# A change to a kernel

A Trainium2 kernel in raw Bass. Each change is traced through the code before it is run; then its result is given, and at the end why.

## The inputs

From the reference program:

~~~python
kernel_name = 'mk_dlrm_tower_d1_rec_r8_26dd7d'
~~~

The reference program's inputs, by name, type and shape:

~~~text
r_dense_features: float32 [512, 128]
ids: int32 [512, 26]
tbl_0: float32 [1250, 128]
tbl_1: float32 [1250, 128]
tbl_2: float32 [12500, 128]
tbl_3: float32 [1000, 128]
tbl_4: float32 [1000, 128]
tbl_5: float32 [1250, 128]
tbl_6: float32 [125000, 128]
tbl_7: float32 [1250, 128]
tbl_8: float32 [1000, 128]
tbl_9: float32 [1250, 128]
tbl_10: float32 [1000, 128]
tbl_11: float32 [1000, 128]
tbl_12: float32 [1250, 128]
tbl_13: float32 [12500, 128]
tbl_14: float32 [1000, 128]
tbl_15: float32 [1250, 128]
tbl_16: float32 [12500, 128]
tbl_17: float32 [1000, 128]
tbl_18: float32 [12500, 128]
tbl_19: float32 [1000, 128]
tbl_20: float32 [1000, 128]
tbl_21: float32 [12500, 128]
tbl_22: float32 [12500, 128]
tbl_23: float32 [12500, 128]
tbl_24: float32 [1000, 128]
tbl_25: float32 [1000, 128]
W_top1: float32 [607, 512]
b_top1: float32 [512]
W_top2: float32 [512, 256]
b_top2: float32 [256]
W_top3: float32 [256, 1]
~~~

## The kernel

This version passes the check below.

~~~python
from contextlib import ExitStack
import numpy as np
import concourse.bass as bass
from concourse import mybir
ALU = mybir.AluOpType
ACT = mybir.ActivationFunctionType
F32 = mybir.dt.float32
F32R = mybir.dt.float32r
BF16 = mybir.dt.bfloat16
I32 = mybir.dt.int32
I16 = mybir.dt.int16
P = 128
B = 512
D = 128
F = 26
N = F + 1
NPAD = 32
RUN = 4
TILES = B // P
BANK = 512
H1, H2 = 512, 256
M1, M2 = H1 // P, H2 // P
ONEHOT_TABLES = [4, 10, 11, 17, 19, 20, 24, 25, 3, 0, 8, 14]
VP = 125
CHUNKS = [8] * 9 + [10] + [8] * 2
CH = max(CHUNKS)
SIZES = sorted(set(CHUNKS))
FIRST_COLUMN = {c: sum(x + 1 for x in SIZES if x < c) for c in SIZES}
ROW_COLUMNS = sum(c + 1 for c in SIZES)
UNITS = [[0], [1, 2], [3, 4], [5, 6], [7, 8], [9], [10, 11]]
UNIT_OF = [u for u, members in enumerate(UNITS) for _ in members]
COMPARED = [CHUNKS[members[0]] - 1 for members in UNITS]
BEFORE_UNIT = [sum(COMPARED[:u]) for u in range(len(UNITS))]
UNIT_RING = 2
IDROW_RING = 3
SLOTS = max(CHUNKS[members[0]] * len(members) for members in UNITS)
assert sum(UNITS, []) == list(range(len(CHUNKS))) and all(len({CHUNKS[h] for h in m}) == 1 for m in UNITS)
LOW_BEFORE = []
_owed = []
for _u, _members in enumerate(UNITS):
    _end = COMPARED[_u]
    _places = {_c: [(h, half) for h in _owed] for half, _c in enumerate((3, 4))}
    for _c, half in ((4 if _u == 1 else _end, 0), (_end, 1)):
        _places[_c] = _places.get(_c, []) + [(_members[0], half)]
    LOW_BEFORE.append(_places)
    _owed = _members[1:]
LOW_AT_END = [(h, half) for h in _owed for half in range(2)]
VP_A = VP // 16 * 16
NOH = len(ONEHOT_TABLES)
TABLE_RING = 4
WORK_RING = 2
ROWS_RING = 2
COLUMNS = [[(0, B)]] * (NOH - 1) + [[(0, P), (P, B)]]
PIECES = NOH + 1
GATHERED = [f for f in range(F) if f not in ONEHOT_TABLES]
SOURCES = [f + 1 for f in GATHERED]
GROUP_SIZES = [4, 4, 3, 3]
GROUP_STARTS = [sum(GROUP_SIZES[:i]) for i in range(len(GROUP_SIZES))]
GROUPS = [(t, SOURCES[i:i + k]) for t in range(TILES) for i, k in zip(GROUP_STARTS, GROUP_SIZES)]
assert sum(GROUP_SIZES) == len(SOURCES)
AFTER_LOOKUP = [[], [], [], [0], [1], [2], [3], [4], [5], [6, 7], [8], []]
IN_GRAM = [9]
IN_GAP = []
BEFORE_GRAM = [[], [], []]
AFTER_LAYER2 = [[10, 11, 12], [13, 14, 15], []]
ORDER = sum(AFTER_LOOKUP, []) + IN_GRAM + IN_GAP
for _t in range(TILES - 1):
    ORDER += BEFORE_GRAM[_t] + AFTER_LAYER2[_t]
assert ORDER == list(range(len(GROUPS)))
GROUPS_UP_TO = [sum(t <= tile for t, _ in GROUPS) for tile in range(TILES)]
WARM_UP = 13
HIGH, LOW = PARTS = range(2)
def rounded(h, half):
    return h + 1 + (half if h == 0 else 1)
TRI = 3
TRIANGLE = []
_at = 0
for _i in range(0, N, TRI):
    TRIANGLE.append((_i, N - 1 - _i, _at))
    _at += TRI * (N - 1 - _i)
ZC = -(-_at // P)
ZUSED = _at
FIRST_COPIES = sum(at < P for _, _, at in TRIANGLE)
FIRST_ROWS = FIRST_COPIES * TRI
BY_VECTOR = len(TRIANGLE) - 2
def runs(features):
    out = []
    for slot, n in enumerate(features):
        if out and out[-1][1] + out[-1][2] == n:
            out[-1][2] += 1
        else:
            out.append([slot, n, 1])
    return out
def packed_w1(w1):
    first_row = [D + sum(N - 1 - a for a in range(i)) for i in range(N)]
    packed = np.zeros((ZC * P, H1), w1.dtype)
    for i, length, at in TRIANGLE:
        for u in range(TRI):
            left = N - 1 - (i + u)
            packed[at + u * length:at + u * length + left] = w1[first_row[i + u]:first_row[i + u] + left]
    chunks = list(packed.reshape(ZC, P, H1)) + [w1[0:D], w1[w1.shape[0] - D:]]
    return np.ascontiguousarray(np.stack(chunks, axis=1))
def build(nc, dense_by_column, ids, ids_by_table, tables, w1, w2, columns, identity, out):
    with ExitStack() as ctx:
        def sb(name, shape, dt):
            return ctx.enter_context(nc.sbuf_tensor(name, shape, dt))
        def sem(name):
            return ctx.enter_context(nc.semaphore(name))
        ident_sb = sb("ident_sb", [P, P], F32)
        row_id = sb("row_id", [P, ROW_COLUMNS], F32)
        distance = sb("distance", [VP, 2, B], F32)
        first_abs = sb("first_abs", [P, 1], F32)
        ident = ident_sb[:, :]
        zeros = sb("zeros", [P, BANK], BF16)
        ids_sb = sb("ids_sb", [P, TILES, F], I32)
        dense_sb = sb("dense_sb", [D, B], F32)
        rows_sb = sb("rows_sb", [P, ROWS_RING, len(GATHERED), D], F32)
        xt = sb("xt", [P, B // RUN, N, RUN], F32)
        table_sb = sb("table_sb", [P, TABLE_RING, CH * D], F32)
        parts_sb = [sb(f"part{i}_sb", [VP, WORK_RING, CH * D], F32R) for i in PARTS]
        idrow = sb("idrow", [P, IDROW_RING, 2, B], I16)
        onehot = sb("onehot", [VP, UNIT_RING, SLOTS, B], F32R)
        zz = table_sb[:, 0, 0:(N + 1) * NPAD].rearrange("p (m n) -> p m n", n=NPAD)
        z = table_sb[:, 1, 0:ZC * P]
        zt = table_sb[:, 1, ZC * P:3 * ZC * P].rearrange("p (t c b) -> p t c b", t=2, c=ZC)
        h1 = table_sb[:, 2, 0:2 * H1].rearrange("p (t m b) -> p t m b", t=2, m=M1)
        h2 = table_sb[:, 3, 0:TILES * H2].rearrange("p (t m b) -> p t m b", t=TILES, m=M2)
        w1_sb = sb("w1_sb", [P, ZC + 2, H1], F32)
        w1d = sb("w1d", [P, H1], F32)
        w2_sb = sb("w2_sb", [P, M1, H2], F32)
        columns_sb = sb("columns_sb", [P, M1 + 2 * M2], F32)
        b1_sb = columns_sb[:, 0:M1]
        b2_sb = columns_sb[:, M1:M1 + M2]
        w3_sb = columns_sb[:, M1 + M2:M1 + 2 * M2]
        y_sb = sb("y_sb", [P, P], F32)
        def bank(name, banks=1):
            return ctx.enter_context(nc.psum_tensor(name, [P, banks, BANK], F32))
        ps_a = bank("ps_a", 2)
        ps_rows = bank("ps_rows", 2)
        ps_gram = bank("ps_gram", 2)
        ps_z = bank("ps_z")
        ps_h2 = bank("ps_h2")
        SPB = NPAD // 2
        ids_landed = sem("ids_landed")
        ident_landed = sem("ident_landed")
        row_id_ready = sem("row_id_ready")
        dense_landed = sem("dense_landed")
        w1_landed = sem("w1_landed")
        layers_landed = sem("layers_landed")
        idrow_landed = [sem(f"idrow_landed{i}") for i in range(IDROW_RING)]
        table_landed = [sem(f"table_landed{i}") for i in range(TABLE_RING)]
        group_landed = [sem(f"group_landed{g}") for g in range(len(GROUPS))]
        zeros_ready = sem("zeros_ready")
        gram_zeroed = sem("gram_zeroed")
        w1d_summed = sem("w1d_summed")
        onehot_ready = sem("onehot_ready")
        last_onehot_ready = sem("last_onehot_ready")
        dense_copied = sem("dense_copied")
        distance_ready = sem("distance_ready")
        part_ready = [sem(f"part{i}_ready") for i in PARTS]
        lookup_done = sem("lookup_done")
        lookup_copied = sem("lookup_copied")
        group_turned = sem("group_turned")
        group_copied = sem("group_copied")
        gram_done = sem("gram_done")
        blocks_turned = sem("blocks_turned")
        first_chunk_packed = sem("first_chunk_packed")
        triangle_packed = sem("triangle_packed")
        z_turned = sem("z_turned")
        z_copied = sem("z_copied")
        h1_done = sem("h1_done")
        h1_low_ready = sem("h1_low_ready")
        h1_high_ready = sem("h1_high_ready")
        h2_done = sem("h2_done")
        h2_ready = sem("h2_ready")
        y_done = sem("y_done")
        y_copied = sem("y_copied")
        stored = sem("stored")
        def unit_onehot(u, c):
            members = UNITS[u]
            chunks = CHUNKS[members[0]]
            slots = onehot[:, u % UNIT_RING, 0:len(members) * chunks, :]
            return slots.rearrange("p (i c) b -> p i c b", c=chunks)[:, :, c, :]
        def diagonal(i, length):
            flat, step = zz[:, :, :].rearrange("p m n -> p (m n)"), NPAD + 1
            first = i * step + 1
            return flat[:, first:first + TRI * step].rearrange("p (r l) -> p r l", r=TRI)[:, :, 0:length]
        def z_bank(t, c):
            return ps_rows[:, 0, :] if t == TILES - 1 and c == 0 else ps_z[:, 0, :]
        def h2_block(t, m):
            return ps_rows[:, 1, 0:P] if t == TILES - 1 and m == M2 - 1 else ps_h2[:, 0, m * P:(m + 1) * P]
        def y_row(t):
            return ps_h2[NPAD * t:NPAD * t + 1, 0, H2:H2 + P]
        def load_ids(queue, u):
            first, n = UNITS[u][0], len(UNITS[u])
            queue.dma_start(idrow[:, u % IDROW_RING, 0:n, :], ids_by_table[:, first:first + n, :]) \
                 .then_inc(idrow_landed[u % IDROW_RING], 16)
        def load_first_table(queue, a, b):
            n = CHUNKS[0] * D
            rows = tables[ONEHOT_TABLES[0]].rearrange("(p c) d -> p (c d)", c=CHUNKS[0])
            queue.dma_start(table_sb[a:b, 0, 0:n], rows[a:b, :]).then_inc(table_landed[0], 16)
        block = ctx.enter_context(nc.Block())
        @block.sync
        def _(sp):
            def load_table(h):
                s, f = h % TABLE_RING, ONEHOT_TABLES[h]
                u = UNIT_OF[h]
                if h == UNITS[u][0]:
                    if u >= IDROW_RING:
                        sp.wait_ge(onehot_ready, BEFORE_UNIT[u - IDROW_RING] + COMPARED[u - IDROW_RING])
                        sp.wait_ge(distance_ready, u - IDROW_RING + 1)
                    load_ids(sp, u)
                if h >= TABLE_RING:
                    sp.wait_ge(part_ready[LOW], 2 * (h - TABLE_RING + 1))
                n = CHUNKS[h] * D
                rows = tables[f].rearrange("(p c) d -> p (c d)", c=CHUNKS[h])
                sp.dma_start(table_sb[0:VP_A, s, 0:n], rows[0:VP_A, :]).then_inc(table_landed[s], 16)
                sp.dma_start(table_sb[VP_A:VP, s, 0:n], rows[VP_A:VP, :]).then_inc(table_landed[s], 16)
            sp.dma_start(ids_sb[:, :, :], ids).then_inc(ids_landed, 16)
            load_first_table(sp, 0, VP_A)
            sp.wait_ge(idrow_landed[0], 16)
            for h in range(1, TABLE_RING):
                load_table(h)
            sp.dma_start(dense_sb[:, :], dense_by_column).then_inc(dense_landed, 16)
            sp.dma_start(ident_sb[:, :], identity).then_inc(ident_landed, 16)
            for h in range(TABLE_RING, NOH):
                load_table(h)
            sp.dma_start(w1_sb[:, :, :], w1).then_inc(w1_landed, 16)
            sp.dma_start(w2_sb[:, :, :], w2).then_inc(layers_landed, 16)
            sp.dma_start(columns_sb[:, :], columns).then_inc(layers_landed, 16)
            sp.wait_ge(y_copied, TILES)
            sp.dma_start(out.rearrange("(t p) o -> t (o p)", p=P), y_sb[0:P:NPAD, :]).then_inc(stored, 16)
            sp.wait_ge(stored, 16)
        @block.gpsimd
        def _(pool):
            for c in SIZES:
                first = FIRST_COLUMN[c]
                pool.iota(row_id[:, first:first + c], [[1, c]], base=0, channel_multiplier=c,
                          allow_small_or_imprecise_dtypes=True).then_inc(row_id_ready, 1)
                pool.iota(row_id[:, first + c:first + c + 1], [[1, 1]], base=1 - c, channel_multiplier=-c,
                          allow_small_or_imprecise_dtypes=True).then_inc(row_id_ready, 1)
            pool.wait_ge(ids_landed, 16)
            for g, (t, features) in enumerate(GROUPS):
                if t >= ROWS_RING and t != GROUPS[g - 1][0]:
                    pool.wait_ge(group_turned, GROUPS_UP_TO[t - ROWS_RING])
                for n in features:
                    f = n - 1
                    pool.indirect_dma_start(
                        rows_sb[:, t % ROWS_RING, GATHERED.index(f), :], None, tables[f],
                        bass.IndirectOffsetOnAxis(ids_sb[:, t, f:f + 1], 0),
                    ).then_inc(group_landed[g], 16)
        @block.tensor
        def _(pe):
            def lookup(h, piece=0):
                w, chunks, u = h % WORK_RING, CHUNKS[h], UNIT_OF[h]
                member = h - UNITS[u][0]
                a, b = COLUMNS[h][piece]
                if h + piece >= 2:
                    pe.wait_ge(lookup_copied, h + piece - 1)
                for half in range(2):
                    for part in PARTS:
                        if part == HIGH:
                            pe.wait_ge(part_ready[HIGH], rounded(h, half))
                        else:
                            pe.wait_ge(part_ready[LOW], 2 * h + 1 + half)
                        for c in range(half * chunks // 2, (half + 1) * chunks // 2):
                            if part == HIGH and c < chunks - 1:
                                pe.wait_ge(onehot_ready, BEFORE_UNIT[u] + c + 1)
                            elif part == HIGH:
                                pe.wait_ge(last_onehot_ready, u + 1)
                            last = pe.matmul(ps_a[:, (h + piece) % 2, a:b], parts_sb[part][:, w, c * D:(c + 1) * D],
                                             unit_onehot(u, c)[:, member, a:b], start=(part == HIGH and c == 0),
                                             stop=(part == LOW and c == chunks - 1))
                last.then_inc(lookup_done, 1)
            def turn_group(g):
                t, features = GROUPS[g]
                if g >= 2:
                    pe.wait_ge(group_copied, g - 1)
                if g == 0:
                    pe.wait_ge(ident_landed, 16)
                pe.wait_ge(group_landed[g], 16 * len(features))
                for slot, n in enumerate(features):
                    last = pe.transpose(ps_rows[:, g % 2, slot * P:(slot + 1) * P],
                                        rows_sb[:, t % ROWS_RING, GATHERED.index(n - 1), :], ident)
                last.then_inc(group_turned, 1)
            def gram(t, half):
                if half == 0:
                    pe.wait_ge(group_copied, GROUPS_UP_TO[t])
                    pe.wait_ge(lookup_copied, PIECES if t else NOH)
                    if t == 0:
                        pe.wait_ge(dense_copied, 1)
                        pe.wait_ge(gram_zeroed, 1)
                    else:
                        pe.wait_ge(blocks_turned, t)
                for s in range(SPB):
                    for j in range(P // NPAD):
                        b = t * P + j * NPAD + half * SPB + s
                        x = xt[:, b // RUN, :, b % RUN]
                        last = pe.matmul(ps_gram[j * NPAD:j * NPAD + N, half, s * N:(s + 1) * N], x, x,
                                         start=True, stop=True)
                if half == 1:
                    last.then_inc(gram_done, 1)
            def turn_z(t, chunks):
                if t < TILES - 1:
                    pe.wait_ge(triangle_packed, t + 1)
                elif 0 in chunks:
                    pe.wait_ge(first_chunk_packed, 1)
                else:
                    pe.wait_ge(triangle_packed, t + 2)
                if t:
                    pe.wait_ge(z_copied, t)
                for c in chunks:
                    last = pe.transpose(z_bank(t, c)[:, c * P:(c + 1) * P], z[:, c * P:(c + 1) * P], ident)
                last.then_inc(z_turned, 1)
            def layer1_dense(t, k):
                if t == 0 and k == 0:
                    pe.wait_ge(w1d_summed, 1)
                    pe.wait_ge(lookup_copied, PIECES)
                elif t:
                    pe.wait_ge(h1_high_ready if k else h1_low_ready, t)
                for m in range(2 * k, 2 * k + 2):
                    pe.matmul(ps_a[:, m // 2, (m % 2) * P:(m % 2 + 1) * P], w1d[:, m * P:(m + 1) * P],
                              dense_sb[:, t * P:(t + 1) * P], start=(m % 2 == 0), stop=False, skip_group_check=True)
            def layer1_pairs(t, k, chunks=range(ZC)):
                if k == 0:
                    if t == 0:
                        pe.wait_ge(w1_landed, 16)
                    pe.wait_ge(z_copied, t + 1 + (t == TILES - 1 and ZC - 1 in chunks))
                for m in range(2 * k, 2 * k + 2):
                    for c in chunks:
                        last = pe.matmul(ps_a[:, k, (m % 2) * P:(m % 2 + 1) * P], w1_sb[:, c, m * P:(m + 1) * P],
                                         zt[:, t % 2, c, :], start=False, stop=(c == ZC - 1), skip_group_check=True)
                if ZC - 1 in chunks:
                    last.then_inc(h1_done, 1)
            def layer2(t, half):
                if half == 0:
                    pe.wait_ge(layers_landed, 32)
                    if t:
                        pe.wait_ge(h2_ready, M2 * t)
                    pe.wait_ge(h1_low_ready, t + 1)
                for k in range(1, M1) if half else range(1):
                    if k == M1 // 2:
                        pe.wait_ge(h1_high_ready, t + 1)
                    for m in range(M2):
                        last = pe.matmul(ps_h2[:, 0, m * P:(m + 1) * P], w2_sb[:, k, m * P:(m + 1) * P], h1[:, t % 2, k, :],
                                         start=(k == 0 and m == 0), stop=(k == M1 - 1), skip_group_check=True)
                if half:
                    last.then_inc(h2_done, 1)
            def layer2_last():
                t = TILES - 1
                pe.wait_ge(y_copied, t)
                for half, ready in enumerate((h1_low_ready, h1_high_ready)):
                    pe.wait_ge(ready, t + 1)
                    for m in range(M2):
                        for k in range(half * M1 // 2, (half + 1) * M1 // 2):
                            last = pe.matmul(h2_block(t, m), w2_sb[:, k, m * P:(m + 1) * P], h1[:, t % 2, k, :],
                                             start=(k == 0), stop=(k == M1 - 1))
                        if half:
                            last.then_inc(h2_done, 1)
            def layer3(tiles):
                for k in range(M2):
                    if tiles[-1] == TILES - 1:
                        pe.wait_ge(h2_ready, M2 * (TILES - 1) + k + 1)
                    elif k == 0:
                        pe.wait_ge(h2_ready, M2 * (tiles[-1] + 1))
                    for t in tiles:
                        last = pe.matmul(y_row(t), w3_sb[:, k:k + 1], h2[:, t, k, :],
                                         start=(k == 0), stop=(k == M2 - 1))
                last.then_inc(y_done, 1)
            pe.wait_ge(zeros_ready, 1)
            for _ in range(WARM_UP):
                pe.matmul(ps_z[:, 0, :], zeros[:, 0:P], zeros[:, :], start=True, stop=True)
            for h in range(NOH):
                lookup(h)
                for g in AFTER_LOOKUP[h]:
                    turn_group(g)
            gram(0, 0)
            for g in IN_GRAM:
                turn_group(g)
            gram(0, 1)
            lookup(NOH - 1, 1)
            for g in IN_GAP:
                turn_group(g)
            turn_z(0, range(ZC))
            for k in range(2):
                layer1_dense(0, k)
            for t in range(TILES - 1):
                layer1_pairs(t, 0)
                for g in BEFORE_GRAM[t]:
                    turn_group(g)
                gram(t + 1, 0)
                layer1_pairs(t, 1)
                gram(t + 1, 1)
                for half in range(2):
                    layer2(t, half)
                for g in AFTER_LAYER2[t]:
                    turn_group(g)
                if t < TILES - 2:
                    layer1_dense(t + 1, 0)
                    turn_z(t + 1, range(ZC))
                    layer1_dense(t + 1, 1)
            t = TILES - 1
            for k in range(2):
                layer1_dense(t, k)
            turn_z(t, range(1))
            layer3(range(TILES - 1))
            layer1_pairs(t, 0, range(1))
            turn_z(t, range(1, ZC))
            layer1_pairs(t, 1, range(1))
            layer1_pairs(t, 0, range(1, ZC))
            layer1_pairs(t, 1, range(1, ZC))
            layer2_last()
            layer3([t])
        @block.vector
        def _(dve):
            dve.memset(zeros[:, :], 0.0).then_inc(zeros_ready, 1)
            dve.memset(ps_gram[:, :, 0:SPB * N], 0.0).then_inc(gram_zeroed, 1)
            dve.wait_ge(row_id_ready, 2 * len(SIZES))
            def compare(u):
                members, w = UNITS[u], u % IDROW_RING
                n = len(members)
                dve.wait_ge(idrow_landed[w], 16 * (u // IDROW_RING + 1))
                if u >= UNIT_RING:
                    dve.wait_ge(lookup_done, UNITS[u - UNIT_RING][-1] + 1)
                first = FIRST_COLUMN[CHUNKS[members[0]]]
                for c in range(COMPARED[u]):
                    for h, half in LOW_BEFORE[u].get(c, []):
                        make_low(h, half)
                    dve.tensor_scalar(unit_onehot(u, c), idrow[0:VP, w, 0:n, :],
                                      row_id[0:VP, first + c:first + c + 1], None, ALU.is_equal).then_inc(onehot_ready, 1)
                for h, half in LOW_BEFORE[u].get(COMPARED[u], []):
                    make_low(h, half)
            def make_low(h, half):
                s, w, middle = h % TABLE_RING, h % WORK_RING, CHUNKS[h] // 2 * D
                columns = slice(middle, CHUNKS[h] * D) if half else slice(0, middle)
                dve.wait_ge(part_ready[HIGH], rounded(h, half))
                dve.tensor_tensor(parts_sb[LOW][:, w, columns], table_sb[0:VP, s, columns],
                                  parts_sb[HIGH][:, w, columns].bitcast(F32), ALU.subtract).then_inc(part_ready[LOW], 1)
            for u in range(len(UNITS)):
                compare(u)
            for h, half in LOW_AT_END:
                make_low(h, half)
            dve.wait_ge(part_ready[LOW], 2 * NOH)
            dve.memset(z[:, ZUSED:], 0.0)
            dve.wait_ge(w1_landed, 16)
            dve.tensor_tensor(w1d[:, :], w1_sb[:, ZC, :], w1_sb[:, ZC + 1, :], ALU.add).then_inc(w1d_summed, 1)
            for t in range(TILES):
                dve.wait_ge(gram_done, t + 1)
                if t:
                    dve.wait_ge(triangle_packed, t)
                blocks = ps_gram[:, :, 0:SPB * N].rearrange("p k (s m) -> p m k s", m=N)
                if t < TILES - 1:
                    dve.transpose(zz[:, 0:N, :], blocks).then_inc(blocks_turned, 1)
                    dve.wait_ge(blocks_turned, t + 1)
                else:
                    dve.transpose(zz[:, 0:FIRST_ROWS, :], blocks[:, 0:FIRST_ROWS]).then_inc(blocks_turned, 1)
                    dve.transpose(zz[:, FIRST_ROWS:N, :], blocks[:, FIRST_ROWS:N]).then_inc(blocks_turned, 1)
                    dve.wait_ge(blocks_turned, t + 2)
                if t:
                    dve.wait_ge(z_turned, t)
                for i, length, at in TRIANGLE if t < TILES - 1 else TRIANGLE[FIRST_COPIES:BY_VECTOR]:
                    last = dve.tensor_copy(
                        z[:, at:at + TRI * length].rearrange("p (r l) -> p r l", r=TRI),
                        diagonal(i, length))
                last.then_inc(triangle_packed, 1)
                dve.wait_ge(h1_done, 2 * (t + 1))
                if t == 0:
                    dve.wait_ge(layers_landed, 32)
                if t >= 2:
                    dve.wait_ge(h2_done, t - 1)
                for m in range(M1 // 2, M1):
                    last = dve.tensor_scalar(h1[:, t % 2, m, :], ps_a[:, 1, (m % 2) * P:(m % 2 + 1) * P],
                                             b1_sb[:, m:m + 1], 0.0, ALU.add, ALU.max)
                last.then_inc(h1_high_ready, 1)
        @block.scalar
        def _(act):
            def round_table(h):
                s, w = h % TABLE_RING, h % WORK_RING
                act.wait_ge(table_landed[s], 32 * (h // TABLE_RING + 1))
                if h >= WORK_RING:
                    act.wait_ge(lookup_done, h - WORK_RING + 1)
                n = CHUNKS[h] * D
                for first, end in ((0, n // 2), (n // 2, n)) if h == 0 else ((0, n),):
                    act.copy(parts_sb[HIGH][:, w, first:end], table_sb[0:VP, s, first:end]).then_inc(part_ready[HIGH], 1)
            def last_onehot(u):
                members, w = UNITS[u], u % IDROW_RING
                n, chunks = len(members), CHUNKS[members[0]]
                negated = FIRST_COLUMN[chunks] + chunks
                act.wait_ge(idrow_landed[w], 16 * (u // IDROW_RING + 1))
                if u:
                    act.wait_ge(last_onehot_ready, u)
                act.activation(distance[:, 0:n, :], idrow[0:VP, w, 0:n, :], ACT.Abs, bias=row_id[0:VP, negated:negated + 1]) \
                   .then_inc(distance_ready, 1)
                if u >= UNIT_RING:
                    act.wait_ge(lookup_done, UNITS[u - UNIT_RING][-1] + 1)
                act.wait_ge(distance_ready, u + 1)
                act.activation(unit_onehot(u, chunks - 1), distance[:, 0:n, :], ACT.Relu, bias=1.0, scale=-1.0) \
                   .then_inc(last_onehot_ready, 1)
            def copy_lookup(h, piece=0):
                act.wait_ge(lookup_done, h + piece + 1)
                a, b = COLUMNS[h][piece]
                act.copy(xt[:, a // RUN:b // RUN, ONEHOT_TABLES[h] + 1, :],
                         ps_a[:, (h + piece) % 2, a:b].rearrange("p (q r) -> p q r", r=RUN)).then_inc(lookup_copied, 1)
            def copy_group(g):
                t, features = GROUPS[g]
                act.wait_ge(group_turned, g + 1)
                for slot, n, count in runs(features):
                    last = act.copy(
                        xt[:, t * P // RUN:(t + 1) * P // RUN, n:n + count, :].rearrange("p q n r -> p n q r"),
                        ps_rows[:, g % 2, slot * P:(slot + count) * P].rearrange("p (n q r) -> p n q r", n=count, r=RUN))
                last.then_inc(group_copied, 1)
            def pack_triangle(copies, turned, packed):
                act.wait_ge(blocks_turned, turned)
                act.wait_ge(z_turned, TILES - 1)
                for i, length, at in copies:
                    last = act.copy(z[:, at:at + TRI * length].rearrange("p (r l) -> p r l", r=TRI),
                                    diagonal(i, length))
                last.then_inc(packed, 1)
            def copy_z(t, chunks=range(ZC)):
                first, count = chunks[0], len(chunks)
                act.wait_ge(z_turned, t + 1 + (first > 0))
                if t >= 2:
                    act.wait_ge(h1_done, 2 * (t - 1))
                act.copy(zt[:, t % 2, first:first + count, :],
                         z_bank(t, first)[:, first * P:(first + count) * P].rearrange("p (c b) -> p c b", c=count)) \
                   .then_inc(z_copied, 1)
            def relu1_low(t):
                act.wait_ge(h1_done, 2 * t + 1)
                if t == 0:
                    act.wait_ge(layers_landed, 32)
                if t >= 2:
                    act.wait_ge(h2_done, t - 1)
                for m in range(M1 // 2):
                    last = act.activation(h1[:, t % 2, m, :], ps_a[:, 0, m * P:(m + 1) * P], ACT.Relu, bias=b1_sb[:, m:m + 1])
                last.then_inc(h1_low_ready, 1)
            def relu2(t):
                for m in range(M2):
                    act.wait_ge(h2_done, t + 1 + (m if t == TILES - 1 else 0))
                    act.activation(h2[:, t, m, :], h2_block(t, m), ACT.Relu, bias=b2_sb[:, m:m + 1]) \
                       .then_inc(h2_ready, 1)
            def copy_y(t):
                act.wait_ge(y_done, 2 if t == TILES - 1 else 1)
                act.copy(y_sb[NPAD * t:NPAD * t + 1, :], y_row(t)).then_inc(y_copied, 1)
            load_ids(act, 0)
            load_first_table(act, VP_A, VP)
            act.wait_ge(zeros_ready, 1)
            act.activation(first_abs[:, :], zeros[:, 0:1], ACT.Abs)
            act.wait_ge(row_id_ready, 2 * len(SIZES))
            last_onehot(0)
            for h in range(WORK_RING):
                round_table(h)
            last_onehot(1)
            for h in range(NOH):
                copy_lookup(h)
                if h + WORK_RING < NOH:
                    round_table(h + WORK_RING)
                u = UNIT_OF[h]
                if h == UNITS[u][-1] and u + UNIT_RING < len(UNITS):
                    last_onehot(u + UNIT_RING)
                if h == WORK_RING:
                    act.wait_ge(dense_landed, 16)
                    act.copy(xt[:, :, 0, :], dense_sb[:, :].rearrange("p (q r) -> p q r", r=RUN)).then_inc(dense_copied, 1)
                for g in AFTER_LOOKUP[h]:
                    copy_group(g)
            for g in IN_GRAM:
                copy_group(g)
            copy_lookup(NOH - 1, 1)
            for g in IN_GAP:
                copy_group(g)
            copy_z(0)
            for t in range(TILES - 1):
                relu1_low(t)
                for g in BEFORE_GRAM[t]:
                    copy_group(g)
                relu2(t)
                for g in AFTER_LAYER2[t]:
                    copy_group(g)
                if t < TILES - 2:
                    copy_z(t + 1)
            pack_triangle(TRIANGLE[:FIRST_COPIES], TILES, first_chunk_packed)
            copy_z(t + 1, range(1))
            pack_triangle(TRIANGLE[BY_VECTOR:], TILES + 1, triangle_packed)
            copy_z(t + 1, range(1, ZC))
            for t in range(TILES - 1):
                copy_y(t)
            t = TILES - 1
            relu1_low(t)
            relu2(t)
            copy_y(t)
_INPUTS = [f"tbl_{f}" for f in range(F)]
def kernel(**inputs):
    import concourse.bacc as bacc
    from concourse.bass_utils import run_bass_kernel_spmd
    nc = bacc.Bacc("TRN2", target_bir_lowering=False, num_devices=1)
    arrays = {name: np.ascontiguousarray(inputs[name]) for name in _INPUTS}
    arrays["dense_by_column"] = np.ascontiguousarray(np.asarray(inputs["r_dense_features"]).T)
    ids = np.asarray(inputs["ids"])
    by_table = ids.T[ONEHOT_TABLES].astype(np.int16)
    arrays["ids_by_table"] = np.ascontiguousarray(np.broadcast_to(by_table[None, :, :], (P, NOH, B)))
    arrays["ids"] = np.ascontiguousarray(ids.reshape(TILES, P, F).transpose(1, 0, 2))
    arrays["w1"] = packed_w1(np.asarray(inputs["W_top1"]))
    arrays["w2"] = np.ascontiguousarray(np.asarray(inputs["W_top2"]).reshape(M1, P, H2).transpose(1, 0, 2))
    b1, b2, w3 = (np.asarray(inputs[name]) for name in ("b_top1", "b_top2", "W_top3"))
    arrays["columns"] = np.ascontiguousarray(
        np.concatenate([b1.reshape(M1, P).T, b2.reshape(M2, P).T, w3.reshape(M2, P).T], axis=1))
    arrays["identity"] = np.eye(P, dtype=np.float32)
    a = {name: nc.dram_tensor(name, x.shape, mybir.dt.from_np(x.dtype), kind="ExternalInput").ap()
         for name, x in arrays.items()}
    out = nc.dram_tensor("y", (B, 1), F32, kind="ExternalOutput").ap()
    build(nc, a["dense_by_column"], a["ids"], a["ids_by_table"], [a[f"tbl_{f}"] for f in range(F)],
          a["w1"], a["w2"], a["columns"], a["identity"], out)
    result = run_bass_kernel_spmd(nc, [arrays], core_ids=[0])
    return result.results[0]["y"]
~~~

## The check

Each version is built for the chip and then run in the instruction-level simulator with its race detector on. The run must end, and the outputs must be finite and agree with the reference within bounds. A version can fail by a data race, a semaphore race, a deadlock, NaN or inf, wrong values, a read of memory that it has not written, or a refusal by the build. The simulator fills memory that was never written with NaN and refuses most reads of bytes that still belong to an earlier tile.

## Change 1, to the kernel above

~~~diff
--- before.py
+++ after.py
@@ -61,13 +61,13 @@
 AFTER_LOOKUP = [[], [], [], [0], [1], [2], [3], [4], [5], [6, 7], [8], []]
 IN_GRAM = [9]
 IN_GAP = []
-BEFORE_GRAM = [[], [], []]
-AFTER_LAYER2 = [[10, 11, 12], [13, 14, 15], []]
-ORDER = sum(AFTER_LOOKUP, []) + IN_GRAM + IN_GAP
-for _t in range(TILES - 1):
-    ORDER += BEFORE_GRAM[_t] + AFTER_LAYER2[_t]
+BEFORE_LAYER1 = [10, 11]
+AFTER_LAYER2 = [12, 13, 14, 15]
+ORDER = sum(AFTER_LOOKUP, []) + IN_GRAM + IN_GAP + BEFORE_LAYER1 + AFTER_LAYER2
 assert ORDER == list(range(len(GROUPS)))
 GROUPS_UP_TO = [sum(t <= tile for t, _ in GROUPS) for tile in range(TILES)]
+PAIRS = TILES // 2
+WIDE = 2 * P
 WARM_UP = 13
 HIGH, LOW = PARTS = range(2)
 def rounded(h, half):
@@ -80,9 +80,6 @@
     _at += TRI * (N - 1 - _i)
 ZC = -(-_at // P)
 ZUSED = _at
-FIRST_COPIES = sum(at < P for _, _, at in TRIANGLE)
-FIRST_ROWS = FIRST_COPIES * TRI
-BY_VECTOR = len(TRIANGLE) - 2
 def runs(features):
     out = []
     for slot, n in enumerate(features):
@@ -122,9 +119,10 @@
         onehot = sb("onehot", [VP, UNIT_RING, SLOTS, B], F32R)
         zz = table_sb[:, 0, 0:(N + 1) * NPAD].rearrange("p (m n) -> p m n", n=NPAD)
         z = table_sb[:, 1, 0:ZC * P]
-        zt = table_sb[:, 1, ZC * P:3 * ZC * P].rearrange("p (t c b) -> p t c b", t=2, c=ZC)
-        h1 = table_sb[:, 2, 0:2 * H1].rearrange("p (t m b) -> p t m b", t=2, m=M1)
+        h1 = table_sb[:, 2, 0:M1 * WIDE].rearrange("p (m b) -> p m b", m=M1)
         h2 = table_sb[:, 3, 0:TILES * H2].rearrange("p (t m b) -> p t m b", t=TILES, m=M2)
+        zt_last = sb("zt_last", [P, ZC, 2, P], F32)
+        zt = [table_sb[:, 1, ZC * P:3 * ZC * P].rearrange("p (c t b) -> p c t b", c=ZC, t=2), zt_last[:, :, :, :]]
         w1_sb = sb("w1_sb", [P, ZC + 2, H1], F32)
         w1d = sb("w1d", [P, H1], F32)
         w2_sb = sb("w2_sb", [P, M1, H2], F32)
@@ -164,7 +162,6 @@
         group_copied = sem("group_copied")
         gram_done = sem("gram_done")
         blocks_turned = sem("blocks_turned")
-        first_chunk_packed = sem("first_chunk_packed")
         triangle_packed = sem("triangle_packed")
         z_turned = sem("z_turned")
         z_copied = sem("z_copied")
@@ -185,12 +182,10 @@
             flat, step = zz[:, :, :].rearrange("p m n -> p (m n)"), NPAD + 1
             first = i * step + 1
             return flat[:, first:first + TRI * step].rearrange("p (r l) -> p r l", r=TRI)[:, :, 0:length]
-        def z_bank(t, c):
-            return ps_rows[:, 0, :] if t == TILES - 1 and c == 0 else ps_z[:, 0, :]
-        def h2_block(t, m):
-            return ps_rows[:, 1, 0:P] if t == TILES - 1 and m == M2 - 1 else ps_h2[:, 0, m * P:(m + 1) * P]
+        def h2_block(m):
+            return (ps_z if m else ps_h2)[:, 0, 0:WIDE]
         def y_row(t):
-            return ps_h2[NPAD * t:NPAD * t + 1, 0, H2:H2 + P]
+            return ps_rows[NPAD * t:NPAD * t + 1, 1, 0:P]
         def load_ids(queue, u):
             first, n = UNITS[u][0], len(UNITS[u])
             queue.dma_start(idrow[:, u % IDROW_RING, 0:n, :], ids_by_table[:, first:first + n, :]) \
@@ -300,70 +295,51 @@
                                          start=True, stop=True)
                 if half == 1:
                     last.then_inc(gram_done, 1)
-            def turn_z(t, chunks):
-                if t < TILES - 1:
-                    pe.wait_ge(triangle_packed, t + 1)
-                elif 0 in chunks:
-                    pe.wait_ge(first_chunk_packed, 1)
-                else:
-                    pe.wait_ge(triangle_packed, t + 2)
+            def turn_z(t):
+                pe.wait_ge(triangle_packed, t + 1)
                 if t:
                     pe.wait_ge(z_copied, t)
-                for c in chunks:
-                    last = pe.transpose(z_bank(t, c)[:, c * P:(c + 1) * P], z[:, c * P:(c + 1) * P], ident)
+                if t == 2:
+                    pe.wait_ge(h2_ready, M2)
+                for c in range(ZC):
+                    last = pe.transpose(ps_z[:, 0, c * P:(c + 1) * P], z[:, c * P:(c + 1) * P], ident)
                 last.then_inc(z_turned, 1)
-            def layer1_dense(t, k):
-                if t == 0 and k == 0:
+            def layer1_dense(p):
+                if p == 0:
                     pe.wait_ge(w1d_summed, 1)
                     pe.wait_ge(lookup_copied, PIECES)
-                elif t:
-                    pe.wait_ge(h1_high_ready if k else h1_low_ready, t)
+                for m in range(M1):
+                    if p and m % 2 == 0:
+                        pe.wait_ge(h1_high_ready if m else h1_low_ready, p)
+                    pe.matmul(ps_a[:, m // 2, (m % 2) * WIDE:(m % 2 + 1) * WIDE], w1d[:, m * P:(m + 1) * P],
+                              dense_sb[:, p * WIDE:(p + 1) * WIDE], start=(m % 2 == 0), stop=False, skip_group_check=True)
+            def layer1_pairs(p, k):
+                if k == 0:
+                    if p == 0:
+                        pe.wait_ge(w1_landed, 16)
+                    pe.wait_ge(z_copied, 2 * p + 2)
                 for m in range(2 * k, 2 * k + 2):
-                    pe.matmul(ps_a[:, m // 2, (m % 2) * P:(m % 2 + 1) * P], w1d[:, m * P:(m + 1) * P],
-                              dense_sb[:, t * P:(t + 1) * P], start=(m % 2 == 0), stop=False, skip_group_check=True)
-            def layer1_pairs(t, k, chunks=range(ZC)):
-                if k == 0:
-                    if t == 0:
-                        pe.wait_ge(w1_landed, 16)
-                    pe.wait_ge(z_copied, t + 1 + (t == TILES - 1 and ZC - 1 in chunks))
-                for m in range(2 * k, 2 * k + 2):
-                    for c in chunks:
-                        last = pe.matmul(ps_a[:, k, (m % 2) * P:(m % 2 + 1) * P], w1_sb[:, c, m * P:(m + 1) * P],
-                                         zt[:, t % 2, c, :], start=False, stop=(c == ZC - 1), skip_group_check=True)
-                if ZC - 1 in chunks:
-                    last.then_inc(h1_done, 1)
-            def layer2(t, half):
-                if half == 0:
-                    pe.wait_ge(layers_landed, 32)
-                    if t:
-                        pe.wait_ge(h2_ready, M2 * t)
-                    pe.wait_ge(h1_low_ready, t + 1)
-                for k in range(1, M1) if half else range(1):
-                    if k == M1 // 2:
-                        pe.wait_ge(h1_high_ready, t + 1)
-                    for m in range(M2):
-                        last = pe.matmul(ps_h2[:, 0, m * P:(m + 1) * P], w2_sb[:, k, m * P:(m + 1) * P], h1[:, t % 2, k, :],
-                                         start=(k == 0 and m == 0), stop=(k == M1 - 1), skip_group_check=True)
-                if half:
-                    last.then_inc(h2_done, 1)
-            def layer2_last():
-                t = TILES - 1
-                pe.wait_ge(y_copied, t)
+                    for c in range(ZC):
+                        last = pe.matmul(ps_a[:, k, (m % 2) * WIDE:(m % 2 + 1) * WIDE], w1_sb[:, c, m * P:(m + 1) * P],
+                                         zt[p][:, c, :, :].rearrange("p t b -> p (t b)"),
+                                         start=False, stop=(c == ZC - 1), skip_group_check=True)
+                last.then_inc(h1_done, 1)
+            def layer2(p):
+                pe.wait_ge(layers_landed, 32)
+                if p:
+                    pe.wait_ge(h2_ready, M2 * p)
                 for half, ready in enumerate((h1_low_ready, h1_high_ready)):
-                    pe.wait_ge(ready, t + 1)
+                    pe.wait_ge(ready, p + 1)
                     for m in range(M2):
                         for k in range(half * M1 // 2, (half + 1) * M1 // 2):
-                            last = pe.matmul(h2_block(t, m), w2_sb[:, k, m * P:(m + 1) * P], h1[:, t % 2, k, :],
+                            last = pe.matmul(h2_block(m), w2_sb[:, k, m * P:(m + 1) * P], h1[:, k, :],
                                              start=(k == 0), stop=(k == M1 - 1))
                         if half:
                             last.then_inc(h2_done, 1)
-            def layer3(tiles):
+            def layer3(p):
                 for k in range(M2):
-                    if tiles[-1] == TILES - 1:
-                        pe.wait_ge(h2_ready, M2 * (TILES - 1) + k + 1)
-                    elif k == 0:
-                        pe.wait_ge(h2_ready, M2 * (tiles[-1] + 1))
-                    for t in tiles:
+                    pe.wait_ge(h2_ready, M2 * p + k + 1)
+                    for t in (2 * p, 2 * p + 1):
                         last = pe.matmul(y_row(t), w3_sb[:, k:k + 1], h2[:, t, k, :],
                                          start=(k == 0), stop=(k == M2 - 1))
                 last.then_inc(y_done, 1)
@@ -381,36 +357,29 @@
             lookup(NOH - 1, 1)
             for g in IN_GAP:
                 turn_group(g)
-            turn_z(0, range(ZC))
+            for half in range(2):
+                gram(1, half)
+            turn_z(0)
+            layer1_dense(0)
+            turn_z(1)
+            for g in BEFORE_LAYER1:
+                turn_group(g)
             for k in range(2):
-                layer1_dense(0, k)
-            for t in range(TILES - 1):
-                layer1_pairs(t, 0)
-                for g in BEFORE_GRAM[t]:
-                    turn_group(g)
-                gram(t + 1, 0)
-                layer1_pairs(t, 1)
-                gram(t + 1, 1)
-                for half in range(2):
-                    layer2(t, half)
-                for g in AFTER_LAYER2[t]:
-                    turn_group(g)
-                if t < TILES - 2:
-                    layer1_dense(t + 1, 0)
-                    turn_z(t + 1, range(ZC))
-                    layer1_dense(t + 1, 1)
-            t = TILES - 1
+                layer1_pairs(0, k)
+                gram(2, k)
+            layer2(0)
+            for g in AFTER_LAYER2:
+                turn_group(g)
+            for half in range(2):
+                gram(3, half)
+            turn_z(2)
+            layer1_dense(1)
+            layer3(0)
+            turn_z(3)
             for k in range(2):
-                layer1_dense(t, k)
-            turn_z(t, range(1))
-            layer3(range(TILES - 1))
-            layer1_pairs(t, 0, range(1))
-            turn_z(t, range(1, ZC))
-            layer1_pairs(t, 1, range(1))
-            layer1_pairs(t, 0, range(1, ZC))
-            layer1_pairs(t, 1, range(1, ZC))
-            layer2_last()
-            layer3([t])
+                layer1_pairs(1, k)
+            layer2(1)
+            layer3(1)
         @block.vector
         def _(dve):
             dve.memset(zeros[:, :], 0.0).then_inc(zeros_ready, 1)
@@ -444,34 +413,34 @@
             dve.memset(z[:, ZUSED:], 0.0)
             dve.wait_ge(w1_landed, 16)
             dve.tensor_tensor(w1d[:, :], w1_sb[:, ZC, :], w1_sb[:, ZC + 1, :], ALU.add).then_inc(w1d_summed, 1)
-            for t in range(TILES):
+            def pack(t):
                 dve.wait_ge(gram_done, t + 1)
                 if t:
                     dve.wait_ge(triangle_packed, t)
                 blocks = ps_gram[:, :, 0:SPB * N].rearrange("p k (s m) -> p m k s", m=N)
-                if t < TILES - 1:
-                    dve.transpose(zz[:, 0:N, :], blocks).then_inc(blocks_turned, 1)
-                    dve.wait_ge(blocks_turned, t + 1)
-                else:
-                    dve.transpose(zz[:, 0:FIRST_ROWS, :], blocks[:, 0:FIRST_ROWS]).then_inc(blocks_turned, 1)
-                    dve.transpose(zz[:, FIRST_ROWS:N, :], blocks[:, FIRST_ROWS:N]).then_inc(blocks_turned, 1)
-                    dve.wait_ge(blocks_turned, t + 2)
+                dve.transpose(zz[:, 0:N, :], blocks).then_inc(blocks_turned, 1)
+                dve.wait_ge(blocks_turned, t + 1)
                 if t:
                     dve.wait_ge(z_turned, t)
-                for i, length, at in TRIANGLE if t < TILES - 1 else TRIANGLE[FIRST_COPIES:BY_VECTOR]:
+                for i, length, at in TRIANGLE:
                     last = dve.tensor_copy(
                         z[:, at:at + TRI * length].rearrange("p (r l) -> p r l", r=TRI),
                         diagonal(i, length))
                 last.then_inc(triangle_packed, 1)
-                dve.wait_ge(h1_done, 2 * (t + 1))
-                if t == 0:
+            def relu1_high(p):
+                dve.wait_ge(h1_done, 2 * (p + 1))
+                if p == 0:
                     dve.wait_ge(layers_landed, 32)
-                if t >= 2:
-                    dve.wait_ge(h2_done, t - 1)
+                else:
+                    dve.wait_ge(h2_done, M2 * p)
                 for m in range(M1 // 2, M1):
-                    last = dve.tensor_scalar(h1[:, t % 2, m, :], ps_a[:, 1, (m % 2) * P:(m % 2 + 1) * P],
+                    last = dve.tensor_scalar(h1[:, m, :], ps_a[:, 1, (m % 2) * WIDE:(m % 2 + 1) * WIDE],
                                              b1_sb[:, m:m + 1], 0.0, ALU.add, ALU.max)
                 last.then_inc(h1_high_ready, 1)
+            for p in range(PAIRS):
+                pack(2 * p)
+                pack(2 * p + 1)
+                relu1_high(p)
         @block.scalar
         def _(act):
             def round_table(h):
@@ -509,37 +478,27 @@
                         xt[:, t * P // RUN:(t + 1) * P // RUN, n:n + count, :].rearrange("p q n r -> p n q r"),
                         ps_rows[:, g % 2, slot * P:(slot + count) * P].rearrange("p (n q r) -> p n q r", n=count, r=RUN))
                 last.then_inc(group_copied, 1)
-            def pack_triangle(copies, turned, packed):
-                act.wait_ge(blocks_turned, turned)
-                act.wait_ge(z_turned, TILES - 1)
-                for i, length, at in copies:
-                    last = act.copy(z[:, at:at + TRI * length].rearrange("p (r l) -> p r l", r=TRI),
-                                    diagonal(i, length))
-                last.then_inc(packed, 1)
-            def copy_z(t, chunks=range(ZC)):
-                first, count = chunks[0], len(chunks)
-                act.wait_ge(z_turned, t + 1 + (first > 0))
-                if t >= 2:
-                    act.wait_ge(h1_done, 2 * (t - 1))
-                act.copy(zt[:, t % 2, first:first + count, :],
-                         z_bank(t, first)[:, first * P:(first + count) * P].rearrange("p (c b) -> p c b", c=count)) \
-                   .then_inc(z_copied, 1)
-            def relu1_low(t):
-                act.wait_ge(h1_done, 2 * t + 1)
-                if t == 0:
+            def copy_z(t):
+                act.wait_ge(z_turned, t + 1)
+                act.copy(zt[t // 2][:, :, t % 2, :],
+                         ps_z[:, 0, 0:ZC * P].rearrange("p (c b) -> p c b", c=ZC)).then_inc(z_copied, 1)
+            def relu1_low(p):
+                act.wait_ge(h1_done, 2 * p + 1)
+                if p == 0:
                     act.wait_ge(layers_landed, 32)
-                if t >= 2:
-                    act.wait_ge(h2_done, t - 1)
+                else:
+                    act.wait_ge(h2_done, M2 * p)
                 for m in range(M1 // 2):
-                    last = act.activation(h1[:, t % 2, m, :], ps_a[:, 0, m * P:(m + 1) * P], ACT.Relu, bias=b1_sb[:, m:m + 1])
+                    last = act.activation(h1[:, m, :], ps_a[:, 0, m * WIDE:(m + 1) * WIDE], ACT.Relu, bias=b1_sb[:, m:m + 1])
                 last.then_inc(h1_low_ready, 1)
-            def relu2(t):
+            def relu2(p):
                 for m in range(M2):
-                    act.wait_ge(h2_done, t + 1 + (m if t == TILES - 1 else 0))
-                    act.activation(h2[:, t, m, :], h2_block(t, m), ACT.Relu, bias=b2_sb[:, m:m + 1]) \
-                       .then_inc(h2_ready, 1)
+                    act.wait_ge(h2_done, M2 * p + m + 1)
+                    act.activation(h2[:, 2 * p:2 * p + 2, m, :],
+                                   h2_block(m).rearrange("p (t b) -> p t b", t=2),
+                                   ACT.Relu, bias=b2_sb[:, m:m + 1]).then_inc(h2_ready, 1)
             def copy_y(t):
-                act.wait_ge(y_done, 2 if t == TILES - 1 else 1)
+                act.wait_ge(y_done, t // 2 + 1)
                 act.copy(y_sb[NPAD * t:NPAD * t + 1, :], y_row(t)).then_inc(y_copied, 1)
             load_ids(act, 0)
             load_first_table(act, VP_A, VP)
@@ -568,25 +527,21 @@
             for g in IN_GAP:
                 copy_group(g)
             copy_z(0)
-            for t in range(TILES - 1):
-                relu1_low(t)
-                for g in BEFORE_GRAM[t]:
-                    copy_group(g)
-                relu2(t)
-                for g in AFTER_LAYER2[t]:
-                    copy_group(g)
-                if t < TILES - 2:
-                    copy_z(t + 1)
-            pack_triangle(TRIANGLE[:FIRST_COPIES], TILES, first_chunk_packed)
-            copy_z(t + 1, range(1))
-            pack_triangle(TRIANGLE[BY_VECTOR:], TILES + 1, triangle_packed)
-            copy_z(t + 1, range(1, ZC))
-            for t in range(TILES - 1):
-                copy_y(t)
-            t = TILES - 1
-            relu1_low(t)
-            relu2(t)
-            copy_y(t)
+            copy_z(1)
+            for g in BEFORE_LAYER1:
+                copy_group(g)
+            relu1_low(0)
+            relu2(0)
+            for g in AFTER_LAYER2:
+                copy_group(g)
+            copy_z(2)
+            copy_y(0)
+            copy_y(1)
+            copy_z(3)
+            relu1_low(1)
+            relu2(1)
+            copy_y(2)
+            copy_y(3)
 _INPUTS = [f"tbl_{f}" for f in range(F)]
 def kernel(**inputs):
     import concourse.bacc as bacc
~~~

### Trace

1. The hunks in order.
 - Constants: `BEFORE_LAYER1 = [10, 11]`, `AFTER_LAYER2 = [12, 13, 14, 15]`, `PAIRS`, `WIDE`. `FIRST_COPIES`, `FIRST_ROWS` and `BY_VECTOR` go.
 - Buffers: `h1` becomes 4 x 256 in table slot 2. `zt` becomes a list: slot 1 columns 384:1152, and a new `zt_last`.
 - Semaphore `first_chunk_packed` goes. `h2_block(m)` is in `ps_h2` or `ps_z`, and `y_row` is in `ps_rows` bank 1.
 - Tensor: `layer1_dense`, `layer1_pairs`, `layer2`, `layer3` work on pairs and `turn_z` on a whole tile, in a new order.
 - Vector: `pack(t)` and `relu1_high(p)`.
 - Scalar: `relu1_low`, `relu2` by pair, `copy_z`, `copy_y` by tile, in a new order; `pack_triangle` goes.

2. Names and order. `ORDER` is 0..9, then 10, 11, then 12..15, so the assert holds. Every use of `z_bank`, `FIRST_COPIES`, `BY_VECTOR`, `BEFORE_GRAM` and `first_chunk_packed` goes with its definition. Every `h2_block` call has one argument.

3. Space. `TRIANGLE` lengths 26, 23, ..., 2 sum to 126, times 3 is 378, so `ZC` = 3. Bytes per partition:
 - `ident_sb` 512, `row_id` 80, `distance` 4096, `first_abs` 4, `zeros` 1024, `ids_sb` 416, `dense_sb` 2048: 8180.
 - `rows_sb` 14336, `xt` 55296, `table_sb` 20480, both parts 20480: running total 118772.
 - `idrow` 6144, `onehot` 2 x 16 x 512 x 4 = 65536: 190452.
 - `w1_sb` 10240, `w1d` 2048, `w2_sb` 4096, `columns_sb` 32, `y_sb` 512: 207380.
 - `zt_last` 3 x 2 x 128 x 4 = 3072: 210452.
 The Trainium skill's SBUF page gives 224 KiB less 16 KiB of scratch, about 208 KiB. About 2,400 bytes remain, enough for small alignment padding. PSUM stays at 2+2+2+1+1 = 8 banks.

4. Views. `zt[0]` has 768 elements, 3 x 2 x 128, ending at 1152 of 1280, clear of `z` (0:384). `h1` takes 1024 of slot 2; `h2` takes 1024 of slot 3. Are the table bytes dead? Vector waits `part_ready[LOW]` for 24 before its pack work, and Scalar's first write waits `z_turned`, which follows `triangle_packed`. That closes it. In `copy_z`, destination `zt[t // 2][:, :, t % 2, :]` and source are both [128, 3, 128]. In `relu2`, both sides are [128, 2, 128].

5. First Tensor trips. `gram(1, 0)` waits `group_copied` 8, `lookup_copied` 13, `blocks_turned` 1. Does running it before `turn_z(0)` close a cycle? Scalar has copied groups 0..9 and runs `copy_lookup(NOH - 1, 1)` once `lookup_done` is 13, already issued on Tensor. Vector gives `blocks_turned` 1 in `pack(0)` on `gram_done` 1. No cycle. `turn_z(0)` needs `triangle_packed` 1. Meanwhile `pack(1)` turns its blocks on `gram_done` 2, then waits `z_turned` 1 before overwriting `z`. `turn_z(1)` waits `triangle_packed` 2 and `z_copied` 1, which protects `ps_z`.

6. Groups 10 and 11. Their turns wait `group_copied` 9 and 10, met by copies already made. The gathers of tile 2 wait `group_turned` 4, those of tile 3 wait 8. Scalar runs `copy_z(0)`, `copy_z(1)`, copies 10 and 11, then `relu1_low(0)`. `gram(2, 0)` waits `group_copied` 12, which depends on nothing later on Tensor, and `blocks_turned` 2, already given inside `pack(1)`.

7. Layer 1 accumulation. `layer1_dense(0)` writes bank 0 columns 0:256 with start, then 256:512 without. By the Trainium skill's PSUM page a start clears the bits of the whole bank in the quadrants written, and a later write on clear bits overwrites. So m = 1 overwrites, and the pair matmuls add to both halves. Bank 1 repeats this for m = 2, 3. No further start lands in these banks until `layer1_dense(1)`, where bank 0 waits `h1_low_ready` 1 and bank 1 waits `h1_high_ready` 1. Each output has 256 columns; two fill the 2 KiB bank. `zt[p][:, c, :, :]` flattens contiguously to 256, matching `dense_sb[:, p * WIDE:...]` in tile order.

8. `h1_done` counts 1, 2 for pair 0 and 3, 4 for pair 1. `relu1_low(p)` waits 1 and 3, `relu1_high(p)` waits 2 and 4. Scalar reads bank 0 while Tensor writes bank 1, so no shared bank. `h1` is no longer doubled: can pair 1 overwrite it too early? Both relu1 functions wait `h2_done` M2 * p = 2, reached only by the last `layer2(0)` matmul.

9. `layer2(0)` on `ps_z`. Tensor has already waited `z_copied` 2 in `layer1_pairs(0, 0)`, so the transposed z is consumed. The m = 0 group sits in `ps_h2` and the m = 1 group in `ps_z`, so each start leaves the other group's bits alone although the halves interleave. `h2_done` becomes 1 after the last write to `ps_h2` and 2 after the last to `ps_z`; `relu2` waits exactly those.

10. Reusing `ps_z`. `turn_z(2)` follows; its copies wait for 2 is old, so what holds the `relu2(0)` read? `pe.wait_ge(h2_ready, M2)` does. `turn_z(3)` waits `z_copied` 3. `layer2(1)` follows `layer1_pairs(1, 0)`, which waits `z_copied` 4, and itself waits `h2_ready` 2 for `ps_h2`.

11. `y_row` in `ps_rows` bank 1. The last reader of that bank is `copy_group(15)`. `layer3(0)` has no group wait of its own, but `gram(3, 0)` earlier on Tensor waits `group_copied` 16. Tiles 0..3 start at partitions 0, 32, 64, 96, one quadrant each, so interleaved starts do not clear one another. `layer3(0)` ends in `y_done` 1 before Scalar reads. `layer3(1)` waits `h2_ready` 3, produced after `copy_y(0)` and `copy_y(1)` in Scalar's FIFO, and touches other quadrants. `h2_ready` values 2p + k + 1 cover both tiles of the pair.

12. Tail for a deadlock.
 - Scalar: `relu2(0)`, copies 12..15, `copy_z(2)`, `copy_y(0)`, `copy_y(1)`, `copy_z(3)`.
 - Tensor: turns 12..15 (waits 11..14), `gram(3)`, `turn_z(2)`, dense 1, `layer3(0)`, `turn_z(3)`.
 - Vector: `relu1_high(0)`, `pack(2)` on `gram_done` 3, `pack(3)` on `gram_done` 4 and `z_turned` 3, then `relu1_high(1)`.
 `gram(3)` needs `blocks_turned` 3 from `pack(2)`, whose needs precede it. `copy_y(0)` needs `y_done` 1, issued before `turn_z(3)`. `turn_z(3)` needs `triangle_packed` 4 and `z_copied` 3, both available. All close. `y_copied` reaches 4 for the store.

13. Removed Scalar packing. `pack(3)` now makes all nine copies itself. The last diagonal starts at 24 x 33 + 1 = 793 and its last read element is 860, below 27 x 32 = 864, so all bytes are written. `zz` reuse is held by `triangle_packed` t, and `z` reuse by `z_turned` t. Each changed compute semaphore has one incrementing engine and exact counts.

14. Weighing. No fault was found in space, shapes, bits, banks or counts. The riskiest new access is the layer 2 output in `ps_z`, shared with `turn_z`; it closes with `pe.wait_ge(h2_ready, M2)` at t = 2 and `pe.wait_ge(z_copied, 2 * p + 2)`. Next is `y_row` in `ps_rows`, closed by the `group_copied` 16 wait of `gram(3, 0)`. The forecast is a pass.

Verdict before the run: it passes the check (chance of passing: 92 in 100).

### Result

The version passed the check. It also gave the right result on a Trainium2 chip.

## Why change 1 passed

A near version failed with a data race:

~~~text
PsumBankConflict: PSUM bank conflict (core 0): Activation READ(ps_h2) and the earlier PE WRITE(ps_h2) both use PSUM bank 7, partitions 0-31, and nothing orders them: the earlier instruction is PE instruction #681 and engine Activation is only synchronized with PE instructions through #679.
Prior Instruction I-1179 :  PE Matmult out=[dt.float32@ps_h2_set+256:[[512, 128], [1, 256]]] in=[dt.float32@table_sb_set+3328:[[5120, 128], [1, 256]], dt.float32@w2_sb_set+896:[[1024, 128], [1, 128]]] start_tensor_calc=False stop_tensor_calc=True tile_size=(128, 128) tile_position=(0, 0)  update:S[h2_done]++1
[cut]
~~~

From that version to this one:

~~~diff
--- before.py
+++ after.py
@@ -163,5 +163,4 @@
         gram_done = sem("gram_done")
         blocks_turned = sem("blocks_turned")
-        first_chunk_packed = sem("first_chunk_packed")
         triangle_packed = sem("triangle_packed")
         z_turned = sem("z_turned")
@@ -184,4 +183,6 @@
             first = i * step + 1
             return flat[:, first:first + TRI * step].rearrange("p (r l) -> p r l", r=TRI)[:, :, 0:length]
+        def h2_block(m):
+            return (ps_z if m else ps_h2)[:, 0, 0:WIDE]
         def y_row(t):
             return ps_rows[NPAD * t:NPAD * t + 1, 1, 0:P]
@@ -299,4 +300,6 @@
                 if t:
                     pe.wait_ge(z_copied, t)
+                if t == 2:
+                    pe.wait_ge(h2_ready, M2)
                 for c in range(ZC):
                     last = pe.transpose(ps_z[:, 0, c * P:(c + 1) * P], z[:, c * P:(c + 1) * P], ident)
@@ -330,6 +333,6 @@
                     for m in range(M2):
                         for k in range(half * M1 // 2, (half + 1) * M1 // 2):
-                            last = pe.matmul(ps_h2[:, 0, m * WIDE:(m + 1) * WIDE], w2_sb[:, k, m * P:(m + 1) * P], h1[:, k, :],
-                                             start=(k == 0 and m == 0), stop=(k == M1 - 1), skip_group_check=True)
+                            last = pe.matmul(h2_block(m), w2_sb[:, k, m * P:(m + 1) * P], h1[:, k, :],
+                                             start=(k == 0), stop=(k == M1 - 1))
                         if half:
                             last.then_inc(h2_done, 1)
@@ -493,5 +496,5 @@
                     act.wait_ge(h2_done, M2 * p + m + 1)
                     act.activation(h2[:, 2 * p:2 * p + 2, m, :],
-                                   ps_h2[:, 0, m * WIDE:(m + 1) * WIDE].rearrange("p (t b) -> p t b", t=2),
+                                   h2_block(m).rearrange("p (t b) -> p t b", t=2),
                                    ACT.Relu, bias=b2_sb[:, m:m + 1]).then_inc(h2_ready, 1)
             def copy_y(t):
~~~

The weakest place is layer 2. `relu2` starts on block m = 0 at `act.wait_ge(h2_done, M2 * p + m + 1)`, while the Tensor engine still has the m = 1 matmuls of the second half to run. `return (ps_z if m else ps_h2)[:, 0, 0:WIDE]` keeps this right by giving each block its own bank.

In the near version both blocks lay in `ps_h2`. The named write has output offset 256, `w2_sb` offset 896 = 3 x 256 + 128 and `table_sb` offset 3328 = 2 x 1280 + 3 x 256, so it is k = 3, m = 1, and it raises `h2_done`. Scalar was synchronized only through #679, two matmuls earlier: the end of m = 0. The reader is therefore likely `relu2` at m = 0; the message names no wait or columns for it. Disjoint columns do not help. The skill's PSUM page and the message both decide by bank and quadrant.

The original kernel kept this safe differently. For tiles 0 to 2, `h2_done` rose only after the whole layer; for the last tile, m = 1 went to `ps_rows` bank 1.

Borrowing `ps_z` is guarded on both sides. `turn_z(2)` has `pe.wait_ge(h2_ready, M2)`, and `layer1_pairs` waits `z_copied` before layer 2 writes there. A version without that `turn_z` wait but with `h2_block` was not run.

The trace in hindsight. Step 9 decided it: `h2_done` 1 follows the last write to `ps_h2`, 2 the last to `ps_z`, and the interleaved starts are in separate banks. Step 10 closed the return of `ps_z` to `turn_z(2)`. Step 14 ranked `ps_z` reuse first; the near failure was the sharing that step 9 had closed. The recount gives 210452 bytes, about 2,400 below the limit of about 208 KiB, nine triangle copies, and 860 as the last element read. The passing build settles the open doubt over alignment padding in step 3. The correct chip run is one observation beside the simulator's pass.

To carry over. When a reader is released after one block while the Tensor engine still writes the next, check that the blocks are in different PSUM banks or quadrants, not merely different columns. If a borrowed bank separates them, check the waits both into and out of the loan.
